# A change to a kernel

A Trainium2 kernel in raw Bass. Each change is traced through the code before it is run; then its result is given, and at the end why.

## The inputs

From the reference program:

~~~python
kernel_name = 'mk_early_fusion_d1_tok_img256_r4_17954a'
~~~

The reference program's inputs, by name, type and shape:

~~~text
x: float32 [16, 3, 224, 224]
txt: float32 [16, 512, 64]
L0_tok_W: float32 [64, 768]
L0_tok_b: float32 [64]
L0_attn_W_qkv: float32 [64, 192]
L0_attn_b_qkv: float32 [192]
L0_attn_W_out: float32 [64, 64]
L0_attn_b_out: float32 [64]
L0_ffn_hl_w: float32 [4, 16, 64]
L0_ffn_hl_b: float32 [4, 16]
L0_ffn_wq: float32 [4, 4, 16, 16]
L0_ffn_wk: float32 [4, 16, 16]
L0_ffn_wv: float32 [4, 16, 16]
L0_ffn_gate_w: float32 [4, 4, 64]
L0_ffn_gate_b: float32 [4, 4]
L0_ffn_ln_g: float32 [16]
L0_ffn_ln_b: float32 [16]
L0_ffn_fc1_w: float32 [16, 16]
L0_ffn_fc1_b: float32 [16]
L0_ffn_fc2_w: float32 [16, 16]
L0_ffn_fc2_b: float32 [16]
L0_ffn_fnorm_g: float32 [16]
L0_ffn_fnorm_b: float32 [16]
L0_ffn_fgate_w: float32 [4, 64]
~~~

## The kernel

This version passes the check below. Parts that the changes do not touch are left out, as marked.

~~~python
import numpy as np
from contextlib import ExitStack
import concourse.bass as bass
from concourse import mybir
from concourse.alu_op_type import AluOpType as ALU
ACT = mybir.ActivationFunctionType
AX = mybir.AxisListType
F32 = mybir.dt.float32
BF16 = mybir.dt.bfloat16
U8 = mybir.dt.uint8
P = 128
BATCH, CHANNELS, IMAGE, PATCH = 16, 3, 224, 16
GRID = IMAGE // PATCH
PATCHES = GRID * GRID
TEXT = 512
E = 64
SEQ = PATCHES + TEXT
TILES = -(-SEQ // P)
TAIL = SEQ - (TILES - 1) * P
PADDED = TILES * P
HEADS, EXPERTS, D = 4, 4, 16
PAIR = 2
PAIRS = BATCH // PAIR
KCHUNKS = CHANNELS * PATCH * PATCH // P
IMG_TAIL = PATCHES - P
TXT_HEAD = P - IMG_TAIL
BANK = 512
LN_EPS = 1e-5
DIV_EPS = 1e-7
NORM_EPS = 1e-12
INNER_EPS = 1e-8
MASKED = -1e30
RAWC = EXPERTS * (D + 1)
SELC = RAWC + EXPERTS * EXPERTS
def columns(parts):
    at, n = {}, 0
    for name, w in parts:
        at[name] = (n, n + w)
        n += w
    return at, n
# ... lines 41 to 45 left out
def packed(columns_of, total, parts):
    w = np.zeros((P, total), np.float32)
    for name, row, block in parts:
        lo, hi = columns_of[name]
        block = np.asarray(block)
        w[row:row + block.shape[0], lo:hi] = block.reshape(block.shape[0], hi - lo)
    return w
def layouts(inputs):
# ... lines 54 to 57 left out
    txt = np.zeros((BATCH, PADDED, E), np.float32)
    txt[:, PATCHES:SEQ] = w["txt"]
    txt = txt.reshape(BATCH, TILES, P, E).transpose(2, 0, 1, 3)
# ... lines 61 to 88 left out
    each = lambda name: rep(np.tile(w[name], HEADS))
    b1 = np.zeros((1, 2 * E), np.float32)
    b1[0, 0:E] = np.tile(w["L0_ffn_fc1_b"], HEADS)
    w3 = packed(W3, W3_COLS, (
        ("sel", 0, sel.reshape(P, HEADS * SELC)), ("f1", 0, f1.reshape(E, 2 * E)), ("f1", E, b1),
        ("f2", 0, f2.reshape(E, E)), ("f2", E, np.tile(w["L0_ffn_fc2_b"], HEADS)[None, :]),
# ... lines 95 to 98 left out
UNITS_S = []
# ... lines 100 to 104 left out
UNITS_M = []
# ... lines 106 to 112 left out
UNITS = len(UNITS_S)
assert UNITS == len(UNITS_M) == 22
SLOTS = HEADS * UNITS
PIECES = ((12, 0, 0, BANK),
# ... lines 117 to 125 left out
LAST_UNIT = [max(u for u, x in enumerate(UNITS_S) if x[0] == j) for j in range(TILES)]
Q_PARTS, K_PARTS = (1, 1, 2, 2, 1, 3), (1, 2, 1, 2, 3, 1)
PARTS = len(Q_PARTS)
KDIM = PARTS * D
MROWS = 3
MASK_LAG, OT_AT, SEL_AT = 1, 27, 35
MAX_STEPS = (
    "max_whole", "max1", "max_rest", "max2", "max3"
)
NORM_STEPS = (
    "a_sum", "a_mean", "a_centred", "a_var", "a_norm"
)
FF_STEPS = (
# ... lines 139 to 143 left out
STEPS = {step: (group, steps) for group, steps in (("max_steps", MAX_STEPS), ("norm_steps", NORM_STEPS), ("ff_steps", FF_STEPS))
         for step in steps}
def query_tile(i):
    return (0, TAIL) if i == 0 else (TAIL + (i - 1) * P, P)
def rows(tile):
    return P if tile < TILES - 1 else TAIL
def build(nc, a, out):
    ctx = ExitStack()
    with ctx:
        signals = {}
        def S(name):
            if name not in signals:
                signals[name] = ctx.enter_context(nc.semaphore(name))
            return signals[name]
        def sb(name, shape, dt=F32, stack=ctx):
            return stack.enter_context(nc.sbuf_tensor(name, shape, dt))
        H = sb("H", [P, BATCH, TILES, E])
        IDENT = sb("IDENT", [P, P])[:, :]
        IDB = sb("IDB", [P, P], BF16)
        MASKB = sb("MASKB", [P, P], BF16)
        W3S = sb("W3S", [P, W3_COLS])
        part3 = lambda name: W3S[:, W3[name][0]:W3[name][1]]
        HLT = part3("hlt")[0:E + 1, :]
        WQ = sb("WQ", [P, 2, P])
        WK = sb("WK", [P, 2 * E])
        HLD = WK[0:E + 1, E:2 * E]
        WV = sb("WV", [P, HEADS, 32])
        F1, F2, FGW = part3("f1"), part3("f2"), part3("fgw")
        SEL = part3("sel").rearrange("p (n c) -> p n c", n=HEADS)
        R = sb("R", [P, HEADS, TILES, D])
        GB = part3("gb").rearrange("p (n e) -> p n e", n=HEADS)
        LNG, LNB, FNG, FNB = (part3(name).rearrange("p (n d) -> p n d", n=HEADS) for name in ("lng", "lnb", "fng", "fnb"))
        NEG_HALF = sb("NEG_HALF", [P, HEADS * TILES])[:, :]
        PS = ctx.enter_context(nc.psum_tensor("PS", [P, 8, BANK], F32))
        first = ExitStack()
        W1S = sb("W1S", [P, W1_COLS], stack=first)
        WT, TOKB = W1S[:, 0:KCHUNKS * E].rearrange("p (c e) -> p c e", c=KCHUNKS), W1S[:, W1["tokb"][0]:W1["tokb"][1]]
        W2S = sb("W2S", [P, W2_COLS], stack=first)
        part2 = lambda name: W2S[:, W2[name][0]:W2[name][1]]
        X = sb("X", [P, PAIRS, PAIR, KCHUNKS, PATCHES], stack=first)
        TOKT = sb("TOKT", [P, PATCHES], stack=first)
        WKBD = sb("WKBD", [P, P], stack=first)
        WQBD = sb("WQBD", [P, P], stack=first)
        VOBD = sb("VOBD", [P, P], stack=first)
        VOW = sb("VOW", [P, E], stack=first)
        BVW = sb("BVW", [P, E], stack=first)
        BVO = sb("BVO", [P, E], stack=first)
        BKQ = sb("BKQ", [P, 2], stack=first)
        CM = sb("CM", [P, 2], stack=first)
        XC = sb("XC", [P, TILES, PAIR, E], stack=first)
        SQ = sb("SQ", [P, TILES, PAIR, E], stack=first)
        XN = sb("XN", [P, 2, TILES, P], stack=first)
        XNT = sb("XNT", [P, PADDED], stack=first)
# ... lines 197 to 200 left out
        KKS = sb("KKS", [P, P + 1], stack=first)
        KKD = sb("KKD", [P, P], stack=first)
        GTB = sb("GTB", [P, P], stack=first)
        KV1 = sb("KV1", [P, E], stack=first)
        KVW = sb("KVW", [P, P + 2], stack=first)
        TMP = sb("TMP", [P, TILES, PAIR, E], stack=first)
        ST = sb("ST", [P, 14, TILES * PAIR], stack=first)
        (MEAN, VAR, VARE, RVAR, RSTD, K2S, K2SE, RK, NQ, Q2E, RQ, NQ2, NQ3, FQ) = (ST[:, n, :] for n in range(14))
        SN = sb("SN", [P, 4], stack=first)
        first.close()
        QA = [sb(f"QA{p}", [P, HEADS * EXPERTS, SEQ], BF16) for p in range(2)]
        KA = [sb(f"KA{p}", [P, HEADS, SEQ], BF16) for p in range(2)]
        PT = [sb(f"PT{j}", [P, EXPERTS, SEQ - j * P]) for j in range(TILES)]
        MT = [sb(f"MT{p}", [P, HEADS, SEQ], U8) for p in range(2)]
        VA = [sb(f"VA{p}", [P, TILES, HEADS, 32]) for p in range(2)]
        XFT = [sb(f"XFT{p}", [P, PADDED]) for p in range(2)]
# ... lines 217 to 219 left out
        QR = sb("QR", [P, SEQ])
# ... lines 221 to 223 left out
        MK = sb("MK", [P, SEQ], U8)
        OT = sb("OT", [P, PADDED])
        RAW = sb("RAW", [P, HEADS, TILES, SELC])
        NM = sb("NM", [P, TILES, HEADS * EXPERTS])
        NP = sb("NP", [P, 2, HEADS * EXPERTS])
        NR = sb("NR", [P, TILES, 8])
        NB = sb("NB", [P, 2, TILES, 3, 8], BF16)
        NT = [sb(f"NT{h}", [24, SEQ], BF16) for h in range(2)]
        AC = sb("AC", [P, TILES, E])
        AS = sb("AS", [P, TILES, E])
        AN = sb("AN", [P, TILES, E])
        GL = sb("GL", [P, HEADS * TILES, EXPERTS, EXPERTS])
        MIXP = sb("MIXP", [P, HEADS * TILES, D, EXPERTS])
        Y = sb("Y", [P, HEADS * TILES, D])
        YC = sb("YC", [P, HEADS * TILES, D])
        FX = sb("FX", [P, TILES, HEADS, D])
        FM = sb("FM", [P, TILES, HEADS, D], BF16)
        FO = sb("FO", [P, TILES, HEADS, D])
        OUT = sb("OUT", [P, TILES, E])
        FXT = sb("FXT", [P, PADDED])
        FMT = sb("FMT", [E, PADDED], BF16)
        HXT = sb("HXT", [P, PADDED])
        FOT = FXT[0:E, :]
        S4 = sb("S4", [P, 6, HEADS * TILES, EXPERTS])
        RD, LG, EG, W4 = (S4[:, n, :, :] for n in range(4))
        FL, FE = (S4[:, n, 0:TILES, :] for n in (4, 5))
        S1 = sb("S1", [P, 20, HEADS * TILES])
        def it_static(it):
            return it if isinstance(it, int) else None
        def schedule(eng, iteration):
            def run(it, p):
                t = it_static(it)
                known = t is not None
                iteration(it, p,
                          C=not known or 0 <= t < BATCH,
                          M=not known or 0 <= t + 1 < BATCH,
                          A=not known or 0 <= t + 2 < BATCH,
                          D1=not known or 0 <= t - 1 < BATCH,
                          prev_a=not known or 0 <= t + 1 < BATCH,
                          first=known and t < 1)
            for it in range(-2, BATCH + 1):
                run(it, it % 2)
        def apart(eng):
            eng.sem_inc(S("apart"), 1)
        def done(eng, step, times):
            group, steps = STEPS[step]
            eng.wait_ge(S(group), (times - 1) * len(steps) + steps.index(step) + 1)
        def at_least(eng, name, value):
            if isinstance(value, int) and value <= 0:
                return
            if name in STEPS:
                done(eng, name, value)
            else:
                eng.wait_ge(S(name), value)
        def halves(width):
            return ((0, width // 2), (width // 2, width))
        S_BANKS, M_BANKS, PV_BANK, MISC = (0, 1), (2, 3, 4), 5, 7
        def ring_bank(banks, p, slot):
            return banks[(slot + (p if SLOTS % len(banks) else 0)) % len(banks)]
        def bank_left(banks, it, p, slot):
            ring = len(banks)
            if slot >= ring:
                return it * SLOTS + slot - ring + 1
            last = max(x for x in range(SLOTS) if ring_bank(banks, 1 - p, x) == ring_bank(banks, p, slot))
            return (it - 1) * SLOTS + last + 1
        def first_out(it):
            return isinstance(it, int) and it == 1
        PROJ_HALF = (2, 0, 1)
        OUT_LAG, NORM_LAG = 0, 8
        PROJ_AT = (22, 27, 39, 42, 65, 73)
        V_AT, TURN_AT, RESID_AT = (3, 5), (18, 20), 21
        DEN_AT, MIX_AT, Y_AT = 16, 31, 33
        FX_AT, FC1_AT, FC2_AT, Z_AT = (49, 50), (51, 54), 60, 63
        FO_AT, FG_AT = (76, 78), 82
        MAX0_AT, MAX1_AT = 56, 11
        CLEARS, WIDE_CLEARS = 13, 3
        def known_first_heads(b):
            return isinstance(b, int) and b < HEADS
        TB = TILES * PAIR
        def pair(i):
            return H[:, i * PAIR:(i + 1) * PAIR, :, :].rearrange("p b t e -> p t b e")
        def two_banks(bank, width=PADDED):
            return PS[:, bank:bank + 2, :].rearrange("p a n -> p (a n)")[:, 0:width]
        def per_token(x, width=E):
            return x.rearrange("p (t b o) -> p t b o", b=PAIR, o=1).broadcast_to((P, TILES, PAIR, width))
        def t2_part(lo, hi):
            return PS[:, 4:6, 0:TILES // 2 * (P + 2)].rearrange("p a (t n) -> p a t n", n=P + 2)[:, :, :, lo:hi]
        KK_AT, GT_AT, KVW_AT, Q4S_AT = 0, 160, 320, 256
        STEPS_FROM = -2
        block = ctx.enter_context(nc.Block())
        @block.sync
        def _(sp):
            sp.dma_start(W1S[:, :], a["w1"]).then_inc(S("w1_in"), 16)
            for i in range(PAIRS):
                sp.dma_start(X[:, i, :, :, :], a["x"][i, :, :, :, :]).then_inc(S(f"x_in{i}"), 16)
            def parts_in(b, p, half, first):
                h8, n2 = half * 8, half * 2
                sp.wait_ge(S("q3"), 6 * b + 2 * half + 4)
                if not first:
                    sp.wait_ge(S("scores"), (b - 2) * SLOTS + (half + 1) * SLOTS // 2)
                for r, (x, y) in enumerate(zip(Q_PARTS, K_PARTS)):
                    sp.dma_start(QA[p][r * D:(r + 1) * D, h8:h8 + 8, :], (Q1, Q2, Q3)[x - 1][:, half, :]
                                 ).then_inc(S(f"q_in{half}"), 16)
                for r, (x, y) in enumerate(zip(Q_PARTS, K_PARTS)):
                    sp.dma_start(KA[p][r * D:(r + 1) * D, n2:n2 + 2, :], (K1, K2B, K3)[y - 1][half * 32:half * 32 + 32, :]
                                 ).then_inc(S(f"k_in{half}"), 16)
            def max_in(b, p, half):
                sp.wait_ge(S("max_sbuf"), 2 * b + half + 1)
                sp.dma_start(QA[p][P - MROWS:P, half * 8:half * 8 + 8, :], NT[half][:, :]).then_inc(S(f"max_in{half}"), 16)
            def iteration(it, p, C, M, A, D1, prev_a, first):
                if prev_a:
                    parts_in(it + 1, 1 - p, 1, first)
                if C:
                    max_in(it, p, 1)
                if prev_a:
                    sp.wait_ge(S("cleared"), 7)
                    sp.wait_ge(S("pads"), 2 * (it + 1) + 2)
                    if not first:
                        sp.wait_ge(S("ot"), HEADS * it)
                    for e in range(EXPERTS):
                        sp.dma_start(MT[1 - p][32 * e:32 * e + D, :, :], MK[E:2 * E, :]).then_inc(S("pads_in"), 16)
                if A:
                    parts_in(it + 2, p, 0, it_static(it) in (-2, -1))
                if M:
                    max_in(it + 1, 1 - p, 0)
                if D1:
                    sp.wait_ge(S("out_made"), it)
                    b = it - 1
                    o = out[bass.ds(b, 1), :, :] if not isinstance(b, int) else out[b:b + 1, :, :]
                    sp.dma_start(o[:, 0:SEQ - TAIL, :].rearrange("o (t p) e -> p (o t) e", p=P), OUT[:, 0:TILES - 1, :]
                                 ).then_inc(S("out_dma"), 16)
                    sp.dma_start(o[:, SEQ - TAIL:SEQ, :].rearrange("o p e -> (o p) e"), OUT[0:TAIL, TILES - 1, :]
                                 ).then_inc(S("out_dma"), 16)
            schedule(sp, iteration)
            sp.wait_ge(S("out_dma"), 32 * BATCH)
        @block.gpsimd
        def _(pool):
            zeros = [(WKBD[:, :], 0.0), (WQBD[:, :], 0.0), (VOBD[:, :], 0.0), (GTB[:, :], 0.0), (KVW[:, :], 0.0),
                     (WV[:, :, :], 0.0), (WQ[E:P, :, :], 0.0), (WK[E:P, :], 0.0), (NEG_HALF, -0.5), (K2N[:, :, P:P + 1], 1.0),
                     (KVW[0:E, P:P + 1], 1.0), (KVW[E:P, P + 1:P + 2], 1.0)]
            for n, (dst, value) in enumerate(zeros):
                pool.memset(dst, value).then_inc(S("zeroed"), 1)
                pool.wait_ge(S("zeroed"), n + 1)
            for step in range(STEPS_FROM, PAIRS + 1):
                nx, back = step + 1, step - 1
                if 0 <= nx < PAIRS:
                    pool.wait_ge(S("rstd"), nx + 1)
                    at_least(pool, "gt_psum", nx - 1)
                    pool.tensor_tensor(XN[:, nx % 2, :, :].rearrange("p t (b e) -> p t b e", b=PAIR), XC[:, :, :, :], per_token(RSTD),
                                       ALU.mult).then_inc(S("xn"), 1)
                    pool.wait_ge(S("w_bvo"), 1)
                    pool.tensor_tensor(pair(nx), pair(nx),
                                       BVO[:, :].rearrange("p (t b e) -> p t b e", t=1, b=1).broadcast_to((P, TILES, PAIR, E)),
                                       ALU.add).then_inc(S("h_bias"), 1)
                if 0 <= back:
                    pool.wait_ge(S("t2"), 2 * (back + 1))
                    pool.wait_ge(S("h_vo"), back + 1)
                    pool.tensor_tensor(pair(back), pair(back), TMP[:, :, :, :], ALU.add).then_inc(S("h2_done"), 1)
            pool.wait_ge(S("h2_done"), PAIRS)
            clears = [(XFT[0][E:P, :], 0.0), (XFT[0][E:E + 1, :], 1.0), (XFT[1][E:P, :], 0.0), (XFT[1][E:E + 1, :], 1.0), (NM[:, :, :], 0.0),
                      (MT[0][:, :, :], 1), (MT[1][:, :, :], 1), (OT[:, :], 1.0), (FXT[E:P, :], 0.0), (FXT[E:E + 1, :], 1.0),
                      (HXT[E:P, :], 0.0), (HXT[E:E + 1, :], 1.0), (QA[1][KDIM:P, :, :], 0.0)]
            assert len(clears) == CLEARS
            def clear(first, end):
                for n in range(first, end):
                    pool.memset(*clears[n]).then_inc(S("cleared"), 1)
                    pool.wait_ge(S("cleared"), n + 1)
            clear(0, 4)
            def iteration(it, p, C, M, A, D1, prev_a, first):
                def mask(b, n, j):
                    r = rows(j)
                    units = [u for u, x in enumerate(UNITS_S) if x[0] == j and x[1] == j * P]
                    pool.wait_ge(S("exped"), b * SLOTS + n * UNITS + max(units) + 1)
                    apart(pool)
                    pool.affine_select(out=PT[j][0:r, :, 0:r], in_=PT[j][0:r, :, 0:r], pattern=[[0, EXPERTS], [1, r]],
                                       compare_op=ALU.is_ge, fill=0.0, base=0, channel_multiplier=-1
                                       ).then_inc(S("masked"), 1)
                for slot in range(SLOTS):
# ... lines 402 to 432 left out
                    if D1:
# ... lines 434 to 456 left out
                        if slot == SLOTS - 1:
# ... lines 458 to 465 left out
                            pool.tensor_tensor(OUT[:, :, :], OUT[:, :, :], H[:, bass.ds(b, 1), :, :].rearrange("p o t e -> p (o t) e"),
                                               ALU.add).then_inc(S("out_made"), 1)
                    for n in range(-1, HEADS):
                        for j in range(TILES):
# ... lines 470 to 476 left out
        def _(act):
            def txt(i):
                b = slice(i * PAIR, (i + 1) * PAIR)
                act.dma_start(H[:, b, 2:TILES, :], a["txt"][:, b, 2:TILES, :]).then_inc(S(f"txt_in{i}"), 16)
                act.dma_start(H[IMG_TAIL:P, b, 1, :], a["txt"][IMG_TAIL:P, b, 1, :]).then_inc(S(f"txt_in{i}"), 16)
            act.dma_start(IDENT, a["ident"]).then_inc(S("ident_in"), 16)
            act.dma_start(W2S[:, :], a["w2"]).then_inc(S("w2_in"), 16)
            txt(0)
            txt(1)
            act.dma_start(W3S[:, :], a["w3"]).then_inc(S("w3_in"), 16)
            for i in range(2, PAIRS):
                txt(i)
            for step in range(STEPS_FROM, PAIRS + 1):
                tk, nx, mid, back = step + 2, step + 1, step, step - 1
                MID, BACK = 0 <= mid < PAIRS, 0 <= back
                if BACK:
                    act.wait_ge(S("q4s_psum"), back + 1)
                    at_least(act, "nq", back)
                    act.activation(NQ, PS[:, 3, Q4S_AT:Q4S_AT + TB], ACT.Sqrt).then_inc(S("q_len"), 1)
                if MID:
                    act.wait_ge(S("xnt_psum"), mid + 1)
                    at_least(act, "q_psum", mid)
                    act.copy(XNT[:, :], two_banks(0)).then_inc(S("xnt"), 1)
                if 0 <= nx < PAIRS:
                    act.wait_ge(S("centred"), nx + 1)
                    at_least(act, "var", nx)
                    act.activation(SQ[:, :, :, :], XC[:, :, :, :], ACT.Square).then_inc(S("squared"), 1)
                if BACK:
                    act.wait_ge(S("gt_psum"), back + 1)
                    at_least(act, "kv1", back)
                    act.copy(KKS[:, :], PS[:, 6, KK_AT:KK_AT + P + 1]).then_inc(S("kks"), 1)
                    at_least(act, "kvw_psum", back)
                    for b in range(PAIR):
                        eb = slice(b * E, (b + 1) * E)
                        act.copy(GTB[eb, eb], PS[eb, 6, GT_AT + b * E:GT_AT + (b + 1) * E]).then_inc(S("gt"), 1)
                if 0 <= nx < PAIRS:
                    act.wait_ge(S("var_rec"), nx + 1)
                    at_least(act, "xn", nx)
                    act.activation(RSTD, RVAR, ACT.Sqrt).then_inc(S("rstd"), 1)
                if BACK:
                    act.wait_ge(S("k_len2"), back + 1)
                    at_least(act, "k_scale", back)
                    act.activation(SN[:, 1:2], SN[:, 0:1], ACT.Sqrt).then_inc(S("k_len"), 1)
                if MID:
                    act.wait_ge(S("k_psum"), mid + 1)
                    act.wait_ge(S("w_bias"), 1)
                    at_least(act, "k2t_psum", mid)
                    act.activation(K2T[:, :], two_banks(2), ACT.Square, bias=BKQ[:, 0:1]).then_inc(S("k2t"), 1)
                    act.wait_ge(S("q_psum"), mid + 1)
                    at_least(act, "t2_psum", mid - 1)
                    act.activation(Q2T[:, mid % 2, :], two_banks(2), ACT.Square, bias=BKQ[:, 1:2]).then_inc(S("q2t"), 1)
                    act.wait_ge(S("q2t"), mid + 1)
                    at_least(act, "q4s_psum", mid)
                    act.activation(Q4T[:, :], Q2T[:, mid % 2, :], ACT.Square).then_inc(S("q4t"), 1)
                if tk < PAIRS:
                    act.wait_ge(S("tok_psum"), tk + 1)
                    at_least(act, "img_psum", tk)
                    act.activation(TOKT[:, :], PS[:, 7, 0:PATCHES], ACT.Identity, bias=TOKB).then_inc(S("tokt"), 1)
                    act.wait_ge(S("img_psum"), tk + 1)
                    b = slice(tk * PAIR, (tk + 1) * PAIR)
                    act.copy(H[:, b, 0, :], PS[:, 7, 2 * P:3 * P].rearrange("p (b e) -> p b e", b=PAIR)).then_inc(S("img_in_h"), 1)
                    act.copy(H[0:IMG_TAIL, b, 1, :], PS[0:IMG_TAIL, 7, 3 * P:4 * P].rearrange("p (b e) -> p b e", b=PAIR)
                             ).then_inc(S("img_in_h"), 1)
            act.wait_ge(S("h2_done"), PAIRS)
            def iteration(it, p, C, M, A, D1, prev_a, first):
                def exponentials(slot):
                    n, u = divmod(slot, UNITS)
                    j, lo, w, e0, ne = UNITS_S[u]
                    count = it * SLOTS + slot
                    r = rows(j)
                    act.wait_ge(S("scores"), count + 1)
                    if UNITS_S[u - 1][0] != j or u == 0:
                        at_least(act, "summed", (it * HEADS + n - 1) * TILES + j + 1)
                    act.activation(PT[j][0:r, e0:e0 + ne, lo - j * P:lo - j * P + w],
                                   PS[0:r, ring_bank(S_BANKS, p, slot), 0:ne * w].rearrange("p (e w) -> p e w", e=ne),
                                   ACT.Exp).then_inc(S("exped"), 1)
                def raw(b, n):
                    act.wait_ge(S("raw_psum"), b * HEADS + n + 1)
                    if n == 0:
                        at_least(act, "mixed", HEADS * b)
                    act.copy(RAW[:, n, :, :], PS[:, 7, 0:TILES * SELC].rearrange("p (t c) -> p t c", t=TILES)).then_inc(S("raw"), 1)
                def maxima(b, half):
                    act.wait_ge(S("max_psum"), 2 * b + half + 1)
                    at_least(act, f"max_in{half}", 16 * b)
                    act.copy(NT[half][:, :], PS[0:24, 7, 0:SEQ // 2].bitcast(BF16)).then_inc(S("max_sbuf"), 1)
# ... lines 562 to 640 left out
        def _(dve):
            def stage(ins, name):
                ins.then_inc(S(STEPS[name][0] if name in STEPS else name), 1)
# ... lines 644 to 665 left out
            def main_weights():
                dve.wait_ge(S("ident_in"), 16)
                dve.tensor_copy(IDB[:, :], IDENT).then_inc(S("w_main"), 1)
                dve.tensor_copy(MASKB[:, :], part2("mask")).then_inc(S("w_main"), 1)
                dve.wait_ge(S("w3_in"), 16)
                dve.wait_ge(S("zeroed"), 8)
                dve.tensor_copy(HLD.rearrange("p (d n) -> p n d", n=HEADS), HLT.rearrange("p (n d) -> p n d", n=HEADS)
                                ).then_inc(S("w_main"), 1)
                dve.wait_ge(S("w_main_psum"), 1)
                for half in range(2):
                    dve.tensor_scalar(WQ[0:E + 1, half, :].rearrange("p (o h) -> p h o", o=D),
                                      PS[0:E + 1, 0, half * P:(half + 1) * P].rearrange("p (h o) -> p h o", o=D),
                                      float(D) ** 0.5, None, ALU.mult).then_inc(S("w_main"), 1)
                    dve.tensor_copy(WK[0:E + 1, half * 32:half * 32 + 32].rearrange("p (o n) -> p n o", n=2),
                                    PS[0:E + 1, 0, 256 + half * 32:256 + half * 32 + 32].rearrange("p (n o) -> p n o", n=2)
                                    ).then_inc(S("w_main"), 1)
                dve.tensor_copy(WV[0:E + 1, :, 0:D], PS[0:E + 1, 0, 320:384].rearrange("p (n d) -> p n d", n=HEADS)).then_inc(S("w_main"), 1)
                dve.memset(WV[E:E + 1, :, D:D + 1], 1.0).then_inc(S("w_main"), 1)
            attention_weights()
            for step in range(STEPS_FROM, PAIRS + 1):
                nx, mid, back = step + 1, step, step - 1
                NORM, MID, BACK = 0 <= nx < PAIRS, 0 <= mid < PAIRS, 0 <= back
                if NORM:
                    dve.wait_ge(S("img_in_h"), 2 * (nx + 1))
                    dve.wait_ge(S(f"txt_in{nx}"), 32)
                    stage(dve.reduce_sum(MEAN, pair(nx), AX.X), "sum")
                    dve.wait_ge(S("sum"), nx + 1)
                    stage(dve.tensor_scalar(MEAN, MEAN, 1.0 / E, None, ALU.mult), "mean")
                    dve.wait_ge(S("mean"), nx + 1)
                    at_least(dve, "xn", nx)
                    stage(dve.tensor_tensor(XC[:, :, :, :], pair(nx), per_token(MEAN), ALU.subtract), "centred")
                if BACK:
                    dve.wait_ge(S("kks"), back + 1)
                    dve.wait_ge(S("ident_in"), 16)
                    stage(dve.tensor_tensor(KKD[:, :], KKS[:, 0:P], IDENT, ALU.mult), "kk")
                    dve.wait_ge(S("kk"), back + 1)
                    stage(dve.reduce_sum(SN[:, 0:1], KKD[:, :], AX.X), "k_len2")
                if NORM:
                    dve.wait_ge(S("squared"), nx + 1)
                    stage(dve.reduce_sum(VAR, SQ[:, :, :, :], AX.X), "var")
                    dve.wait_ge(S("var"), nx + 1)
                    stage(dve.tensor_scalar(VARE, VAR, 1.0 / E, LN_EPS, ALU.mult, ALU.add), "var_eps")
                    dve.wait_ge(S("var_eps"), nx + 1)
                    at_least(dve, "rstd", nx)
                    stage(dve.reciprocal(RVAR, VARE), "var_rec")
                if step == -1:
                    main_weights()
                if BACK:
                    dve.wait_ge(S("k_len"), back + 1)
                    stage(dve.tensor_scalar(SN[:, 2:3], SN[:, 1:2], NORM_EPS, float(SEQ) ** 0.5, ALU.max, ALU.mult), "k_len_max")
                    dve.wait_ge(S("k_len_max"), back + 1)
                    stage(dve.reciprocal(SN[:, 3:4], SN[:, 2:3]), "k_scale")
# ... lines 718 to 722 left out
                if BACK:
                    dve.wait_ge(S("kvw_psum"), back + 1)
                    stage(dve.scalar_tensor_tensor(KV1[:, :], BVW[:, :], KKS[:, P:P + 1], PS[:, 6, KVW_AT:KVW_AT + E],
                                                   ALU.mult, ALU.add), "kv1")
                    dve.wait_ge(S("kv1"), back + 1)
                    dve.wait_ge(S("k_scale"), back + 1)
                    at_least(dve, "t2_psum", back)
                    for b in range(PAIR):
                        eb = slice(b * E, (b + 1) * E)
                        stage(dve.tensor_scalar(KVW[eb, eb], KV1[eb, :], SN[eb, 3:4], None, ALU.mult), "kvw")
                if MID:
                    k2t = two_banks(0).rearrange("p (t b e) -> p t b e", t=TILES, b=PAIR)
                    dve.wait_ge(S("k2t_psum"), mid + 1)
                    stage(dve.reduce_sum(K2S, k2t, AX.X), "k2s")
                    dve.wait_ge(S("k2s"), mid + 1)
                    stage(dve.tensor_scalar(K2SE, K2S, DIV_EPS, None, ALU.add), "k2s_eps")
                    dve.wait_ge(S("k2s_eps"), mid + 1)
                    stage(dve.reciprocal(RK, K2SE), "rk")
                    dve.wait_ge(S("rk"), mid + 1)
                    at_least(dve, "gt_psum", mid)
                    stage(dve.tensor_tensor(K2N[:, :, 0:P].rearrange("p t (b e) -> p t b e", b=PAIR), k2t, per_token(RK), ALU.mult), "kn")
                if BACK:
                    dve.wait_ge(S("t2_psum"), back + 1)
                    stage(dve.tensor_scalar(Q2E.rearrange("p (a t b) -> p a t b", a=2, b=PAIR), t2_part(P, P + 2), DIV_EPS, None, ALU.add),
                          "q2s_eps")
                    dve.wait_ge(S("q2s_eps"), back + 1)
                    stage(dve.reciprocal(RQ, Q2E), "rq")
                    dve.wait_ge(S("q_len"), back + 1)
                    dve.wait_ge(S("rq"), back + 1)
                    stage(dve.tensor_tensor(NQ2, NQ, RQ, ALU.mult), "nq")
                    dve.wait_ge(S("nq"), back + 1)
                    stage(dve.tensor_scalar(NQ2, NQ2, NORM_EPS, None, ALU.max), "nq_max")
                    dve.wait_ge(S("nq_max"), back + 1)
                    stage(dve.reciprocal(NQ3, NQ2), "nq_rec")
                    dve.wait_ge(S("nq_rec"), back + 1)
                    stage(dve.tensor_tensor(FQ, NQ3, RQ, ALU.mult), "fq")
                    dve.wait_ge(S("fq"), back + 1)
                    at_least(dve, "h2_done", back)
                    for a in range(2):
                        t3 = slice(a * TILES // 2, (a + 1) * TILES // 2)
                        stage(dve.tensor_tensor(TMP[:, t3, :, :],
# ... lines 764 to 766 left out
                                                .broadcast_to((P, TILES // 2, PAIR, E)), ALU.mult), "t2")
            dve.wait_ge(S("h2_done"), PAIRS)
            def iteration(it, p, C, M, A, D1, prev_a, first):
                def maximum(b, slot):
                    n, u = divmod(slot, UNITS)
                    i, lo, w, e0, ne = UNITS_M[u]
                    r = query_tile(i)[1]
                    heads = slice(n * EXPERTS + e0, n * EXPERTS + e0 + ne)
                    dst = NM[0:r, i, heads] if lo == 0 else NP[0:r, i - (TILES - 2), heads]
                    dve.wait_ge(S("max_scores"), b * SLOTS + slot + 1)
                    dve.tensor_reduce(dst, PS[0:r, ring_bank(M_BANKS, 1 - p, slot), 0:ne * w].rearrange("p (e w) -> p e w", e=ne), AX.X, ALU.max,
                                      negate=True).then_inc(S("maxed"), 1)
# ... lines 779 to 797 left out
                def sums(b, n, q):
                    dve.wait_ge(S("summed"), (b * HEADS + n + 1) * TILES)
                    dve.wait_ge(S("pads_in"), 16 * EXPERTS * (b + 1))
                    at_least(dve, "raw_psum", b * HEADS + n)
                    stage(dve.tensor_tensor(OT[:, 0:SEQ], PS[:, PV_BANK:PV_BANK + 2, :].rearrange("p a w -> p (a w)")[:, 0:SEQ],
                                            MT[q][:, n, :], ALU.mult), "ot")
# ... lines 804 to 965 left out
        def _(pe):
            def tokens(i):
                pe.wait_ge(S("w1_in"), 16)
                pe.wait_ge(S(f"x_in{i}"), 16)
                at_least(pe, "img_in_h", 2 * i)
                for c in range(KCHUNKS):
                    for b in range(PAIR):
                        mm = pe.matmul(PS[b * E:(b + 1) * E, 7, 0:PATCHES], WT[:, c, :], X[:, i, b, c, :],
                                       start=(c == 0), stop=(c == KCHUNKS - 1))
                mm.then_inc(S("tok_psum"), 1)
            def turn_image(i):
                pe.wait_ge(S("ident_in"), 16)
                pe.wait_ge(S("tokt"), i + 1)
                pe.transpose(PS[:, 7, 2 * P:3 * P], TOKT[:, 0:P], IDENT)
                pe.transpose(PS[0:IMG_TAIL, 7, 3 * P:4 * P], TOKT[:, P:PATCHES], IDENT).then_inc(S("img_psum"), 1)
            def attention_weights():
                pe.wait_ge(S("w2_in"), 16)
                pe.matmul(PS[:, 6, 0:E], part2("wvt")[0:E, :], part2("wout")[0:E, :], start=True, stop=True)
                pe.matmul(PS[:, 6, E:2 * E], part2("bv")[0:E, :], part2("wout")[0:E, :], start=True, stop=True)
                pe.matmul(PS[:, 6, 2 * E:2 * E + 2], part2("centre"), part2("bkq"), start=True, stop=True).then_inc(S("w_made"), 1)
            def main_weights():
                hl = part2("hl")[0:E, :]
                pe.matmul(PS[0:E + 1, 0, 0:256], hl, part2("bq")[0:E, :], start=True, stop=True)
                pe.matmul(PS[0:E + 1, 0, 256:384], hl, part2("bkv")[0:E, :], start=True, stop=True).then_inc(S("w_main_psum"), 1)
            def attention_step(step):
                tk, mid, back = step + 2, step, step - 1
                MID, BACK = 0 <= mid < PAIRS, 0 <= back
# ... lines 993 to 1028 left out
                if BACK:
                    pe.wait_ge(S("kks"), back + 1)
                    pe.wait_ge(S("gt"), 2 * (back + 1))
                    pe.matmul(PS[:, 6, KVW_AT:KVW_AT + E], GTB[:, :], VOW[:, :], start=True, stop=True).then_inc(S("kvw_psum"), 1)
                if MID:
                    pe.wait_ge(S("k2t"), mid + 1)
                    for t in range(TILES):
                        mm = pe.transpose(two_banks(0)[:, t * P:(t + 1) * P], K2T[:, t * P:(t + 1) * P], IDENT)
                    mm.then_inc(S("k2t_psum"), 1)
                    for lo, hi in ((0, BANK), (BANK, PADDED)):
# ... lines 1039 to 1042 left out
                if BACK:
                    pe.wait_ge(S("kvw"), 2 * (back + 1))
                    if MID:
                        pe.wait_ge(S("h_vo"), mid + 1)
# ... lines 1047 to 1067 left out
                def side_bank(name, count):
                    at_least(pe, last_taken[0], last_taken[1])
                    last_taken[:] = [name, count]
                def side(width):
                    return PS[:, MISC, 0:width]
                def scores(slot):
                    n, u = divmod(slot, UNITS)
                    j, lo, w, e0, ne = UNITS_S[u]
                    r = rows(j)
                    if slot % (SLOTS // 2) == 0:
                        pe.wait_ge(S(f"max_in{n // 2}"), 16 * (it + 1))
                    at_least(pe, "exped", bank_left(S_BANKS, it, p, slot))
                    h0 = n * EXPERTS + e0
                    pe.matmul(PS[0:r, ring_bank(S_BANKS, p, slot), 0:ne * w], KA[p][:, n, j * P:j * P + r],
                              QA[p][:, h0:h0 + ne, lo:lo + w], start=True, stop=True).then_inc(S("scores"), 1)
# ... lines 1083 to 1119 left out
                def to_tokens(b, n, part):
                    if part == 0:
                        side_bank("raw", b * HEADS + n + 1)
                        pe.wait_ge(S("ot"), b * HEADS + n + 1)
                    for t in range(part * TILES // 2, (part + 1) * TILES // 2):
                        mm = pe.matmul(side(TILES * SELC)[:, t * SELC:(t + 1) * SELC], OT[:, t * P:(t + 1) * P], SEL[:, n, :],
                                       start=True, stop=True)
                    if part == 1:
                        mm.then_inc(S("raw_psum"), 1)
                def turn_maxima(b, half):
                    side_bank("max_sbuf", 2 * b + half + 1)
                    done(pe, "max3", 2 * b + half + 1)
                    bank = PS[0:24, MISC, 0:SEQ // 2].bitcast(BF16)
                    apart(pe)
                    for i in range(TILES):
                        s0, r = query_tile(i)
                        mm = pe.transpose(bank[:, s0:s0 + r], NB[0:r, half, i, :, :], IDB[0:r, 0:r])
                    mm.then_inc(S("max_psum"), 1)
                def turn(src, t0, t1):
                    for t in range(t0, t1):
                        mm = pe.transpose(side(BANK)[0:E, (t - t0) * P:(t - t0 + 1) * P], src(t), IDENT)
                    return mm
# ... lines 1142 to 1237 left out
def kernel(**inputs):
# ... lines 1239 to 1244 left out
    for name, v in layouts(inputs).items():
        v = np.ascontiguousarray(v)
        arrays["in_" + name] = v
        aps[name] = nc.dram_tensor("in_" + name, v.shape, _mybir.dt.from_np(v.dtype), kind="ExternalInput").ap()
    out = nc.dram_tensor("out_0", (BATCH, SEQ, E), _mybir.dt.float32, kind="ExternalOutput").ap()
# ... lines 1250 to 1253 left out
~~~

## The check

Each version is built for the chip and then run in the instruction-level simulator with its race detector on. The run must end, and the outputs must be finite and agree with the reference within bounds. A version can fail by a data race, a semaphore race, a deadlock, NaN or inf, wrong values, a read of memory that it has not written, or a refusal by the build. The simulator fills memory that was never written with NaN and refuses most reads of bytes that still belong to an earlier tile.

## Change 1, to the kernel above

~~~diff
--- before.py
+++ after.py
@@ -198,14 +198,15 @@
         K2N = sb("K2N", [P, TILES, P + 1], stack=first)
         Q2T = sb("Q2T", [P, 2, PADDED], stack=first)
         Q4T = sb("Q4T", [P, PADDED], stack=first)
-        KKS = sb("KKS", [P, P + 1], stack=first)
+        KKS = sb("KKS", [P, 1], stack=first)
         KKD = sb("KKD", [P, P], stack=first)
         GTB = sb("GTB", [P, P], stack=first)
         KV1 = sb("KV1", [P, E], stack=first)
         KVW = sb("KVW", [P, P + 2], stack=first)
         TMP = sb("TMP", [P, TILES, PAIR, E], stack=first)
-        ST = sb("ST", [P, 14, TILES * PAIR], stack=first)
-        (MEAN, VAR, VARE, RVAR, RSTD, K2S, K2SE, RK, NQ, Q2E, RQ, NQ2, NQ3, FQ) = (ST[:, n, :] for n in range(14))
+        ST = sb("ST", [P, 9, TILES * PAIR], stack=first)
+        (SUM, VAR, STD, RSTD, K2SE, RK, NQ, QLEN, FQ) = (ST[:, n, :] for n in range(9))
+        EPS = sb("EPS", [P, 1], stack=first)
         SN = sb("SN", [P, 4], stack=first)
         first.close()
         QA = [sb(f"QA{p}", [P, HEADS * EXPERTS, SEQ], BF16) for p in range(2)]
@@ -308,7 +309,7 @@
             return x.rearrange("p (t b o) -> p t b o", b=PAIR, o=1).broadcast_to((P, TILES, PAIR, width))
         def t2_part(lo, hi):
             return PS[:, 4:6, 0:TILES // 2 * (P + 2)].rearrange("p a (t n) -> p a t n", n=P + 2)[:, :, :, lo:hi]
-        KK_AT, GT_AT, KVW_AT, Q4S_AT = 0, 160, 320, 256
+        KK_AT, GT_AT, KVW_AT, Q4S_AT, T2_END = 0, 160, 320, 256, TILES // 2 * (P + 2)
         STEPS_FROM = -2
         block = ctx.enter_context(nc.Block())
         @block.sync
@@ -316,6 +317,9 @@
             sp.dma_start(W1S[:, :], a["w1"]).then_inc(S("w1_in"), 16)
             for i in range(PAIRS):
                 sp.dma_start(X[:, i, :, :, :], a["x"][i, :, :, :, :]).then_inc(S(f"x_in{i}"), 16)
+                b = slice(i * PAIR, (i + 1) * PAIR)
+                sp.dma_start(H[:, b, 2:TILES, :], a["txt"][:, b, 2:TILES, :]).then_inc(S(f"txt_in{i}"), 16)
+                sp.dma_start(H[IMG_TAIL:P, b, 1, :], a["txt"][IMG_TAIL:P, b, 1, :]).then_inc(S(f"txt_in{i}"), 16)
             def parts_in(b, p, half, first):
                 h8, n2 = half * 8, half * 2
                 sp.wait_ge(S("q3"), 6 * b + 2 * half + 4)
@@ -360,7 +364,7 @@
         def _(pool):
             zeros = [(WKBD[:, :], 0.0), (WQBD[:, :], 0.0), (VOBD[:, :], 0.0), (GTB[:, :], 0.0), (KVW[:, :], 0.0),
                      (WV[:, :, :], 0.0), (WQ[E:P, :, :], 0.0), (WK[E:P, :], 0.0), (NEG_HALF, -0.5), (K2N[:, :, P:P + 1], 1.0),
-                     (KVW[0:E, P:P + 1], 1.0), (KVW[E:P, P + 1:P + 2], 1.0)]
+                     (KVW[0:E, P:P + 1], 1.0), (KVW[E:P, P + 1:P + 2], 1.0), (EPS[:, :], LN_EPS)]
             for n, (dst, value) in enumerate(zeros):
                 pool.memset(dst, value).then_inc(S("zeroed"), 1)
                 pool.wait_ge(S("zeroed"), n + 1)
@@ -475,17 +479,9 @@
             schedule(pool, iteration)
         @block.scalar
         def _(act):
-            def txt(i):
-                b = slice(i * PAIR, (i + 1) * PAIR)
-                act.dma_start(H[:, b, 2:TILES, :], a["txt"][:, b, 2:TILES, :]).then_inc(S(f"txt_in{i}"), 16)
-                act.dma_start(H[IMG_TAIL:P, b, 1, :], a["txt"][IMG_TAIL:P, b, 1, :]).then_inc(S(f"txt_in{i}"), 16)
             act.dma_start(IDENT, a["ident"]).then_inc(S("ident_in"), 16)
             act.dma_start(W2S[:, :], a["w2"]).then_inc(S("w2_in"), 16)
-            txt(0)
-            txt(1)
             act.dma_start(W3S[:, :], a["w3"]).then_inc(S("w3_in"), 16)
-            for i in range(2, PAIRS):
-                txt(i)
             for step in range(STEPS_FROM, PAIRS + 1):
                 tk, nx, mid, back = step + 2, step + 1, step, step - 1
                 MID, BACK = 0 <= mid < PAIRS, 0 <= back
@@ -504,24 +500,30 @@
                 if BACK:
                     act.wait_ge(S("gt_psum"), back + 1)
                     at_least(act, "kv1", back)
-                    act.copy(KKS[:, :], PS[:, 6, KK_AT:KK_AT + P + 1]).then_inc(S("kks"), 1)
+                    act.copy(KKS[:, :], PS[:, 6, KK_AT + P:KK_AT + P + 1]).then_inc(S("kks"), 1)
                     at_least(act, "kvw_psum", back)
                     for b in range(PAIR):
                         eb = slice(b * E, (b + 1) * E)
                         act.copy(GTB[eb, eb], PS[eb, 6, GT_AT + b * E:GT_AT + (b + 1) * E]).then_inc(S("gt"), 1)
-                if 0 <= nx < PAIRS:
-                    act.wait_ge(S("var_rec"), nx + 1)
-                    at_least(act, "xn", nx)
-                    act.activation(RSTD, RVAR, ACT.Sqrt).then_inc(S("rstd"), 1)
-                if BACK:
-                    act.wait_ge(S("k_len2"), back + 1)
-                    at_least(act, "k_scale", back)
-                    act.activation(SN[:, 1:2], SN[:, 0:1], ACT.Sqrt).then_inc(S("k_len"), 1)
                 if MID:
                     act.wait_ge(S("k_psum"), mid + 1)
                     act.wait_ge(S("w_bias"), 1)
                     at_least(act, "k2t_psum", mid)
                     act.activation(K2T[:, :], two_banks(2), ACT.Square, bias=BKQ[:, 0:1]).then_inc(S("k2t"), 1)
+                if 0 <= nx < PAIRS:
+                    act.wait_ge(S("var"), nx + 1)
+                    act.activation(STD, VAR, ACT.Sqrt, bias=EPS[:, 0:1], scale=1.0 / E).then_inc(S("std"), 1)
+                if BACK:
+                    act.wait_ge(S("k_len2"), back + 1)
+                    at_least(act, "k_scale", back)
+                    act.activation(SN[:, 1:2], SN[:, 0:1], ACT.Sqrt, scale=float(SEQ)).then_inc(S("k_len"), 1)
+                    act.wait_ge(S("kv1"), back + 1)
+                    act.wait_ge(S("k_scale"), back + 1)
+                    at_least(act, "t2_psum", back)
+                    for b in range(PAIR):
+                        eb = slice(b * E, (b + 1) * E)
+                        act.activation(KVW[eb, eb], KV1[eb, :], ACT.Copy, scale=SN[eb, 3:4]).then_inc(S("kvw"), 1)
+                if MID:
                     act.wait_ge(S("q_psum"), mid + 1)
                     at_least(act, "t2_psum", mid - 1)
                     act.activation(Q2T[:, mid % 2, :], two_banks(2), ACT.Square, bias=BKQ[:, 1:2]).then_inc(S("q2t"), 1)
@@ -688,54 +690,46 @@
                 if NORM:
                     dve.wait_ge(S("img_in_h"), 2 * (nx + 1))
                     dve.wait_ge(S(f"txt_in{nx}"), 32)
-                    stage(dve.reduce_sum(MEAN, pair(nx), AX.X), "sum")
+                    stage(dve.reduce_sum(SUM, pair(nx), AX.X), "sum")
                     dve.wait_ge(S("sum"), nx + 1)
-                    stage(dve.tensor_scalar(MEAN, MEAN, 1.0 / E, None, ALU.mult), "mean")
-                    dve.wait_ge(S("mean"), nx + 1)
                     at_least(dve, "xn", nx)
-                    stage(dve.tensor_tensor(XC[:, :, :, :], pair(nx), per_token(MEAN), ALU.subtract), "centred")
+                    stage(dve.scalar_tensor_tensor(XC[:, :, :, :], per_token(SUM), -1.0 / E, pair(nx), ALU.mult, ALU.add), "centred")
+                    dve.wait_ge(S("squared"), nx + 1)
+                    at_least(dve, "std", nx)
+                    stage(dve.reduce_sum(VAR, SQ[:, :, :, :], AX.X), "var")
+                if step == -1:
+                    main_weights()
                 if BACK:
-                    dve.wait_ge(S("kks"), back + 1)
+                    dve.wait_ge(S("gt"), 2 * (back + 1))
                     dve.wait_ge(S("ident_in"), 16)
-                    stage(dve.tensor_tensor(KKD[:, :], KKS[:, 0:P], IDENT, ALU.mult), "kk")
+                    stage(dve.tensor_tensor(KKD[:, :], PS[:, 6, KK_AT:KK_AT + P], IDENT, ALU.mult), "kk")
                     dve.wait_ge(S("kk"), back + 1)
                     stage(dve.reduce_sum(SN[:, 0:1], KKD[:, :], AX.X), "k_len2")
                 if NORM:
-                    dve.wait_ge(S("squared"), nx + 1)
-                    stage(dve.reduce_sum(VAR, SQ[:, :, :, :], AX.X), "var")
-                    dve.wait_ge(S("var"), nx + 1)
-                    stage(dve.tensor_scalar(VARE, VAR, 1.0 / E, LN_EPS, ALU.mult, ALU.add), "var_eps")
-                    dve.wait_ge(S("var_eps"), nx + 1)
-                    at_least(dve, "rstd", nx)
-                    stage(dve.reciprocal(RVAR, VARE), "var_rec")
-                if step == -1:
-                    main_weights()
-                if BACK:
-                    dve.wait_ge(S("k_len"), back + 1)
-                    stage(dve.tensor_scalar(SN[:, 2:3], SN[:, 1:2], NORM_EPS, float(SEQ) ** 0.5, ALU.max, ALU.mult), "k_len_max")
-                    dve.wait_ge(S("k_len_max"), back + 1)
-                    stage(dve.reciprocal(SN[:, 3:4], SN[:, 2:3]), "k_scale")
+                    dve.wait_ge(S("std"), nx + 1)
+                    stage(dve.reciprocal(RSTD, STD), "rstd")
                 if MID:
                     dve.wait_ge(S("vo_psum"), mid + 1)
                     dve.wait_ge(S("h_bias"), mid + 1)
                     stage(dve.tensor_tensor(pair(mid), two_banks(4).rearrange("p (t b e) -> p t b e", t=TILES, b=PAIR), pair(mid), ALU.add),
                           "h_vo")
                 if BACK:
+                    dve.wait_ge(S("k_len"), back + 1)
+                    stage(dve.tensor_scalar(SN[:, 2:3], SN[:, 1:2], NORM_EPS * float(SEQ) ** 0.5, None, ALU.max), "k_len_max")
+                    dve.wait_ge(S("k_len_max"), back + 1)
+                    at_least(dve, "kvw", 2 * back)
+                    stage(dve.reciprocal(SN[:, 3:4], SN[:, 2:3]), "k_scale")
                     dve.wait_ge(S("kvw_psum"), back + 1)
-                    stage(dve.scalar_tensor_tensor(KV1[:, :], BVW[:, :], KKS[:, P:P + 1], PS[:, 6, KVW_AT:KVW_AT + E],
+                    dve.wait_ge(S("kks"), back + 1)
+                    stage(dve.scalar_tensor_tensor(KV1[:, :], BVW[:, :], KKS[:, 0:1], PS[:, 6, KVW_AT:KVW_AT + E],
                                                    ALU.mult, ALU.add), "kv1")
-                    dve.wait_ge(S("kv1"), back + 1)
-                    dve.wait_ge(S("k_scale"), back + 1)
-                    at_least(dve, "t2_psum", back)
-                    for b in range(PAIR):
-                        eb = slice(b * E, (b + 1) * E)
-                        stage(dve.tensor_scalar(KVW[eb, eb], KV1[eb, :], SN[eb, 3:4], None, ALU.mult), "kvw")
                 if MID:
                     k2t = two_banks(0).rearrange("p (t b e) -> p t b e", t=TILES, b=PAIR)
                     dve.wait_ge(S("k2t_psum"), mid + 1)
-                    stage(dve.reduce_sum(K2S, k2t, AX.X), "k2s")
+                    k2s = PS[:, 1, PADDED - BANK:PADDED - BANK + TB]
+                    stage(dve.reduce_sum(k2s, k2t, AX.X), "k2s")
                     dve.wait_ge(S("k2s"), mid + 1)
-                    stage(dve.tensor_scalar(K2SE, K2S, DIV_EPS, None, ALU.add), "k2s_eps")
+                    stage(dve.tensor_scalar(K2SE, k2s, DIV_EPS, None, ALU.add), "k2s_eps")
                     dve.wait_ge(S("k2s_eps"), mid + 1)
                     stage(dve.reciprocal(RK, K2SE), "rk")
                     dve.wait_ge(S("rk"), mid + 1)
@@ -743,19 +737,14 @@
                     stage(dve.tensor_tensor(K2N[:, :, 0:P].rearrange("p t (b e) -> p t b e", b=PAIR), k2t, per_token(RK), ALU.mult), "kn")
                 if BACK:
                     dve.wait_ge(S("t2_psum"), back + 1)
-                    stage(dve.tensor_scalar(Q2E.rearrange("p (a t b) -> p a t b", a=2, b=PAIR), t2_part(P, P + 2), DIV_EPS, None, ALU.add),
-                          "q2s_eps")
+                    q2s = PS[:, 4, T2_END:T2_END + TB]
+                    stage(dve.tensor_scalar(q2s.rearrange("p (a t b) -> p a t b", a=2, b=PAIR), t2_part(P, P + 2), DIV_EPS, NORM_EPS,
+                                            ALU.add, ALU.mult), "q2s_eps")
                     dve.wait_ge(S("q2s_eps"), back + 1)
-                    stage(dve.reciprocal(RQ, Q2E), "rq")
                     dve.wait_ge(S("q_len"), back + 1)
-                    dve.wait_ge(S("rq"), back + 1)
-                    stage(dve.tensor_tensor(NQ2, NQ, RQ, ALU.mult), "nq")
+                    stage(dve.tensor_tensor(QLEN, q2s, NQ, ALU.max), "nq")
                     dve.wait_ge(S("nq"), back + 1)
-                    stage(dve.tensor_scalar(NQ2, NQ2, NORM_EPS, None, ALU.max), "nq_max")
-                    dve.wait_ge(S("nq_max"), back + 1)
-                    stage(dve.reciprocal(NQ3, NQ2), "nq_rec")
-                    dve.wait_ge(S("nq_rec"), back + 1)
-                    stage(dve.tensor_tensor(FQ, NQ3, RQ, ALU.mult), "fq")
+                    stage(dve.reciprocal(FQ, QLEN), "fq")
                     dve.wait_ge(S("fq"), back + 1)
                     at_least(dve, "h2_done", back)
                     for a in range(2):
@@ -1026,15 +1015,17 @@
                     for t in range(TILES):
                         mm = pe.matmul(two_banks(4)[:, t * P:(t + 1) * P], XNT[:, t * P:(t + 1) * P], VOBD[:, :], start=True, stop=True)
                     mm.then_inc(S("vo_psum"), 1)
-                if BACK:
-                    pe.wait_ge(S("kks"), back + 1)
-                    pe.wait_ge(S("gt"), 2 * (back + 1))
-                    pe.matmul(PS[:, 6, KVW_AT:KVW_AT + E], GTB[:, :], VOW[:, :], start=True, stop=True).then_inc(S("kvw_psum"), 1)
                 if MID:
                     pe.wait_ge(S("k2t"), mid + 1)
                     for t in range(TILES):
                         mm = pe.transpose(two_banks(0)[:, t * P:(t + 1) * P], K2T[:, t * P:(t + 1) * P], IDENT)
                     mm.then_inc(S("k2t_psum"), 1)
+                if BACK:
+                    pe.wait_ge(S("kks"), back + 1)
+                    pe.wait_ge(S("gt"), 2 * (back + 1))
+                    pe.wait_ge(S("kk"), back + 1)
+                    pe.matmul(PS[:, 6, KVW_AT:KVW_AT + E], GTB[:, :], VOW[:, :], start=True, stop=True).then_inc(S("kvw_psum"), 1)
+                if MID:
                     for lo, hi in ((0, BANK), (BANK, PADDED)):
                         mm = pe.matmul(two_banks(2)[:, lo:hi], WQBD[:, :], XNT[:, lo:hi], start=True, stop=True)
                     mm.then_inc(S("q_psum"), 1)
~~~

### Trace

1. The hunks, in order.
 - Allocation: KKS shrinks to [P, 1]; ST goes from 14 rows to 9 with new names SUM, STD and QLEN; EPS [P, 1] is new.
 - T2_END is 6 // 2 * 130 = 390.
 - The sync queue takes over the text DMAs into H, on `txt_in{i}`; the scalar queue loses them.
 - Pool: `zeros` gets a thirteenth entry, `(EPS[:, :], LN_EPS)`.
 - ACT: KKS copies one column of bank 6. STD = Sqrt(VAR / E + EPS) on `std` replaces the Sqrt of RVAR. The k_len Sqrt gets a scale. The KVW scaling moves here. The second projection block follows it.
 - DVE: `centred` becomes one fused instruction, `var` moves earlier, KKD reads PSUM bank 6, and RSTD is now a reciprocal. k2s lives in bank 1 and q2s in bank 4. The `mean`, `var_eps`, `var_rec`, `rq`, `nq_max` and `nq_rec` steps go.
 - PE: the kvw matmul moves after the K2T transposes and also waits on `kk`.

2. Sizes. TILES = 6, PADDED = 768, TB = 12. ST falls by 5 * 12 * 4 = 240 bytes, KKS by 512, and EPS adds 4 before any padding. Space is not at risk. The later buffers reuse this region. Pool's clears stand after `pool.wait_ge(S("h2_done"), PAIRS)`, and ACT and DVE also wait for that value before their main iterations. The last SN, KVW, FQ and TMP uses feed `t2` and then `h2_done`, so the reuse stays behind them.

3. Text DMAs. For i = 0 two DMAs add 16 + 16 to `txt_in0`, and DVE waits `wait_ge(S(f"txt_in{nx}"), 32)`. Each pair has its own semaphore, so only the full 32 satisfies the wait. ACT writes tile 0 and partitions 0..67 of tile 1; the DMAs write partitions 68..127 of tile 1 and tiles 2..5. These are disjoint. The interleaving with X loads only delays them.

4. Does anything order the EPS write before its first read? The write is memset n = 12, `pool.memset(dst, value).then_inc(S("zeroed"), 1)`, which brings `zeroed` from 12 to 13. The read is `act.activation(STD, VAR, ACT.Sqrt, bias=EPS[:, 0:1], scale=1.0 / E)`, first issued at step -1 with nx = 0. Its wait is `act.wait_ge(S("var"), nx + 1)`, that is `var` >= 1.

5. The sources of `var` = 1 are followed backwards. DVE needs `squared` >= 1 from ACT, which needs `centred` >= 1. That needs `sum` >= 1, `img_in_h` >= 2 and `txt_in0` >= 32. At nx = 0, `at_least(dve, "xn", 0)` emits no wait. `img_in_h` comes from ACT after `img_psum` and `tok_psum`, and those rest on w1, x and identity DMAs. None of these printed links passes through Pool.

6. Could an unseen line supply the order? `attention_weights` on DVE and part of `attention_step` on PE are left out. The diff leaves them untouched, and before the change `zeroed` could reach only 12, so a wait in the passing code could not require 13. Seeing 12 does not cover the thirteenth memset, because Pool issues it only after `pool.wait_ge(S("zeroed"), 12)`. The printed DVE wait in `main_weights` asks for 8 and now stands after `var`.

7. Could another Pool signal cover it? Pool's next signal after `zeroed` = 13 is `xn`, behind `pool.wait_ge(S("rstd"), 1)`. RSTD 1 is `dve.reciprocal(RSTD, STD)` behind `std` >= 1, which is the very activation that reads EPS. The dependency runs from the read to Pool's next signal. From step 0 the read is covered, since DVE waits on `xn` before `centred`. The first read is not. The Trainium skill's overview states that engines run in parallel and synchronize only through semaphores. This is an unordered write and read of EPS. In practice thirteen memsets will probably finish before image projection and layer-norm sums, so the value is probably right, but nothing enforces it.

8. The rest of the norm chain. STD for nx = 1 is overwritten after `var` >= 2; DVE reached that only past `xn` >= 1, which needed `rstd` >= 1, so the old STD was read. VAR reuse has `at_least(dve, "std", nx)`, SQ reuse has `var`, and RSTD reuse sits behind `xn`. The fused expression is SUM * (-1/64) + x, which is the same centring.

9. The KKD read of bank 6. DVE waits `gt` >= 2 * (back + 1), so both ACT copies and the preceding `kks` copy out of bank 6 are complete. PE then waits on `kk` before writing KVW_AT in that bank. No two engines overlap there, as the PSUM page of the Trainium skill demands by bank and quadrant.

10. KVW on ACT. It waits for `kv1` and `k_scale` at back + 1, and for `t2_psum` at back. KV1 is rewritten only after `at_least(dve, "kvw", 2 * back)`, and so is SN column 3. The zero memsets of KVW are already ordered: by step 1 ACT has waited on `xnt_psum` for pairs that required `xn`, which Pool issues after all thirteen memsets.

11. Cycle test at back = 0, step 1. ACT posts `gt`, `k2t` and `std`, then needs `k_len2`. DVE posts `var`, `kk` and `k_len2`, then needs `std`, `vo_psum` and `k_len`. PE posts `k2t_psum` and kvw after `k2t`, `gt` and `kk`. ACT then gets `kv1` and `k_scale`, posts `kvw`, and goes to `q_psum`, which PE issues right after kvw. No printed cycle appears. At step 8, MID and NORM are off. The BACK block of DVE still waits `std` >= nx + 1 = 10?

12. That needs settling. The printed diff has in its last trips `if NORM:` removed or kept: the line above `dve.wait_ge(S("std"), nx + 1)` is the context `if NORM:`, and the removed lines follow it. The wait is therefore under NORM and never asks for more than 8.

13. PSUM scratch. k2s occupies columns 256..267 of bank 1, past the 768 used columns; q2s occupies columns 390..401 of bank 4, past the t2 blocks. Both are fp32 VectorE writes, which are legal. `tensor_tensor(QLEN, q2s, NQ, ALU.max)` has one PSUM tensor input. Each same-engine read has its semaphore wait. The PE waits that guard the next write of these banks are partly left out.

14. Algebra. The old FQ is 1 / (max(NQ / Q2E, eps) * Q2E) = 1 / max(NQ, eps * Q2E), which the new form computes. The k norm uses sqrt(SEQ * s) against eps * sqrt(SEQ), again equal to the old product.

15. Weighing. The layer-norm reuse, bank 6, KVW and the arithmetic close. The missing order on EPS is met at step -1 on every schedule, before any later access. The forecast is a data race between Pool's memset of EPS and ACT's bias read.

Verdict before the run: it fails with a data race (chance of passing: 8 in 100).

### Result

The version was refused by the build.

~~~text
AssertionError: scalar_tensor_tensor: in1 lowers to [[6144, 128], [64, 6], [384, 2], [1, 64]], which has 3 free dimensions of more than one element; the compiler back end takes at most two besides the partition dimension (contiguous dimensions merge: slice or rearrange the operand so that they do, or issue one scalar_tensor_tensor per outer index) (the compiler back end: "ScalarTensorTensor instruction requires 2D or 3D inputs")
  line 1241, in kernel: build(nc, aps, out)
  line 642, in build: @block.vector
  line 696, in _: stage(dve.scalar_tensor_tensor(XC[:, :, :, :], per_token(SUM), -1.0 / E, pair(nx), ALU.mult, ALU.add), "centred")
~~~

## Trying a fix

The message is about `in1` of the new `centred` instruction, `pair(nx)`. That view puts tiles before batches. Its strides are 64 over 6 tiles, 384 over 2 batches and 1 over 64 elements; batches lie 6 * 64 = 384 apart, so nothing merges and three free dimensions remain. `scalar_tensor_tensor` takes two. Replacing the subtract by this instruction set off the refusal. A repair needs operands of two free dimensions: one instruction per batch of the pair, which keeps the fused centring. Each signals, so ACT must wait for 2 * (nx + 1) before `Square` reads XC. The other printed `scalar_tensor_tensor`, `kv1`, has one free dimension. Behind the refusal stands the missing order of steps 4 to 7: ACT needs `zeroed` at 13 before it reads EPS.

~~~diff
--- before.py
+++ after.py
@@ -495,5 +495,5 @@
                     act.copy(XNT[:, :], two_banks(0)).then_inc(S("xnt"), 1)
                 if 0 <= nx < PAIRS:
-                    act.wait_ge(S("centred"), nx + 1)
+                    act.wait_ge(S("centred"), 2 * (nx + 1))
                     at_least(act, "var", nx)
                     act.activation(SQ[:, :, :, :], XC[:, :, :, :], ACT.Square).then_inc(S("squared"), 1)
@@ -513,4 +513,5 @@
                 if 0 <= nx < PAIRS:
                     act.wait_ge(S("var"), nx + 1)
+                    act.wait_ge(S("zeroed"), 13)
                     act.activation(STD, VAR, ACT.Sqrt, bias=EPS[:, 0:1], scale=1.0 / E).then_inc(S("std"), 1)
                 if BACK:
@@ -694,5 +695,7 @@
                     dve.wait_ge(S("sum"), nx + 1)
                     at_least(dve, "xn", nx)
-                    stage(dve.scalar_tensor_tensor(XC[:, :, :, :], per_token(SUM), -1.0 / E, pair(nx), ALU.mult, ALU.add), "centred")
+                    for b in range(PAIR):
+                        stage(dve.scalar_tensor_tensor(XC[:, :, b, :], per_token(SUM)[:, :, b, :], -1.0 / E, pair(nx)[:, :, b, :],
+                                                       ALU.mult, ALU.add), "centred")
                     dve.wait_ge(S("squared"), nx + 1)
                     at_least(dve, "std", nx)
~~~

For each batch the operands have at most 6 by 64 free elements, which is two dimensions. The two writes cover XC, and the doubled count makes ACT wait for both. Pool's memsets wait for nothing outside Pool, so the wait for 13 cannot deadlock, and it orders the EPS write. The risks are a left-out wait on `centred`, a further build rule on the scratch in PSUM or the `ACT.Copy` scale, and the left-out PE waits around banks 0, 1 and 4. A pass is more likely than not. Chance of passing: 76 in 100.

The patched version passed the check.

The run confirms that the build accepts both per-batch instructions and that the check finds no race. The patched version was not run on a chip. The patch cures both faults and keeps the centring fused, but spends two instructions and two signals a pair instead of one. No run tested the wait for `zeroed` alone, so its need rests on the code. It is repeated for each pair; once, ahead of ACT's step loop, would also do.

## Why change 1 failed

The deciding rule is the build's, quoted there from the compiler back end: a `scalar_tensor_tensor` operand may keep at most two free dimensions of more than one element, counted after contiguous ones merge. Before the change the same view went into `dve.tensor_tensor(..., ALU.subtract)`, and the build accepted it in that instruction.

The second fault, which the build stopped from being run, has its own rule: a reader on another engine needs a wait that covers the write. Before the change no `EPS` existed. `LN_EPS` was an immediate of `var_eps` on DVE, so no memset had to be ordered before it.

On a chip. The build refuses this version, so no program exists and nothing reaches a chip.

The trace in hindsight. Step 8 went wrong. It said "The fused expression is SUM * (-1/64) + x, which is the same centring" and checked only the algebra. It assumed that an operand legal for `tensor_tensor` stays legal for `scalar_tensor_tensor`, and no step worked out the steps and counts of `pair(nx)`, though the shape of `H` and the rearrangement in `pair` are printed.

Steps 4 to 7 name a second fault: nothing printed orders the `EPS` memset before the first Sqrt. That reasoning holds, and the patched version supplies the order with `act.wait_ge(S("zeroed"), 13)`. Step 15, however, forecast the race, although a refusal precedes any run.

To carry over. When a change fuses `tensor_tensor` and a scalar step into `scalar_tensor_tensor`, lower every tensor operand to its steps and counts, merge contiguous dimensions, and check that at most two free ones remain.
